# A change to a kernel

A Trainium2 kernel in raw Bass for eight cores. Each change is traced through the code before it is run; then its result is given, and at the end why.

## The inputs

From the reference program:

~~~python
kernel_name = 'mk_decoder_preln_d1_seqx_r8_0b6122'
~~~

The reference program's inputs, by name, type and shape, before any split over the cores:

~~~text
x: float32 [4, 256, 128]
ctx_1024: float32 [4, 1601, 128]
L0_attn_P_q: float32 [16, 128, 64]
L0_attn_P_k: float32 [16, 128, 64]
L0_attn_P_v: float32 [16, 128, 64]
L0_attn_P_o: float32 [16, 128, 64]
L0_xattn_Wq: float32 [128, 1024]
L0_xattn_bq: float32 [1024]
L0_xattn_Wk: float32 [128, 1024]
L0_xattn_bk: float32 [1024]
L0_xattn_Wv: float32 [128, 1024]
L0_xattn_bv: float32 [1024]
L0_xattn_Wo: float32 [1024, 128]
L0_xattn_bo: float32 [128]
L0_xattn_ln_gamma: float32 [128]
L0_xattn_ln_beta: float32 [128]
L0_ffn_w_gate: int32 [384, 128]
L0_ffn_w_up: int32 [384, 128]
L0_ffn_w_down: int32 [128, 384]
~~~

## The kernel

This version passes the check below. Parts that the changes do not touch are left out, as marked.

~~~python
from contextlib import ExitStack
import concourse.bass as bass
from concourse import mybir
ALU = mybir.AluOpType
ACT = mybir.ActivationFunctionType
AX = mybir.AxisListType
F32 = mybir.dt.float32
F32R = mybir.dt.float32r
BF16 = mybir.dt.bfloat16
I32 = mybir.dt.int32
EPS = 1e-5
MASKED = -1e30
CORES = 8
P = 128
def decoder_layer(nc, x, mask, ctx_t, ctx_k, pq, pk, pv, po, wq, bq_t, wk_t, bk_t, wv_t, bv_t, wo, bo, gamma, beta,
                  w_gate_t, w_up_t, w_down_t, out):
    SQ, D = x.shape
    SK = ctx_t.shape[1]
    HV = pv.shape[1]
    DK = 64
    H = HV // DK
    NP = H // 2
    KT = -(-SK // P)
    KL = SK - (KT - 1) * P
    FT = KT - 1
    SKP = SK + SK % 2
    BANK = 512
    CUTS = (0, BANK, 2 * BANK, 2 * BANK + (SK - 2 * BANK) // 4 * 2, SK)
    CH = len(CUTS) - 1
    HID = w_gate_t.shape[1]
    HT = HID // P
    TEMP = 1.0 / float(DK) ** 0.5
    SHARP = float(DK) ** 0.5
    GROUPS = H // 4
    with ExitStack() as ctx:
        def sb(name, shape, dt=F32):
            return ctx.enter_context(nc.sbuf_tensor(name, shape, dt))
        def pb(name, shape):
            return ctx.enter_context(nc.psum_tensor(name, shape, F32))
        def sem(name):
            return ctx.enter_context(nc.semaphore(name))
        w_pq, w_pk, w_pv = sb("w_pq", [P, HV]), sb("w_pk", [P, HV]), sb("w_pv", [P, HV])
        w_po = sb("w_po", [P, NP, D])
        w_wq = sb("w_wq", [P, HV])
        w_wk = sb("w_wk", [P, NP, D])
        w_wv = sb("w_wv", [P, NP, D])
        w_wo = sb("w_wo", [P, NP, D])
# ... lines 48 to 51 left out
        mask_in = sb("mask_in", [P, SQ])
        ctx_raw = sb("ctx_raw", [P, SKP])
        keys_raw = sb("keys_raw", [P, KT, D])
        ident = sb("ident", [P, P])
        ident_b = sb("ident_b", [P, P], BF16)
# ... lines 57 to 63 stand in the diff
        bo_all = sb("bo_all", [P, D])
        w_vo = sb("w_vo", [P, H, D])
        gate_w, up_w = sb("gate_w", [P, HID]), sb("up_w", [P, HID])
        down_w = sb("down_w", [P, HT, D])
        ctx_hi, ctx_lo = sb("ctx_hi", [P, SKP], F32R), sb("ctx_lo", [P, SKP], F32R)
        keys_hi, keys_lo = sb("keys_hi", [P, KT, D], F32R), sb("keys_lo", [P, KT, D], F32R)
        x_in = sb("x_in", [P, 2, D])
        x1, x2 = sb("x1", [P, D]), sb("x2", [P, D])
        xn0, xn1, xn2 = sb("xn0", [P, 2, D]), sb("xn1", [P, D]), sb("xn2", [P, D])
# ... lines 73 to 82 stand in the diff
        mx, mx3, nb, ebias = sb("mx", [P, H, CH]), sb("mx3", [P, H]), sb("nb", [P, H]), sb("ebias", [P, H])
        spare = sb("spare", [P, 1])
        sums, sum1, rsum = sb("sums", [P, H, CH]), sb("sum1", [P, H]), sb("rsum", [P, H])
        probs = sb("probs", [P, 2, SK])
        pt_hi, pt_lo = sb("pt_hi", [P, 2, KT, 2, P], F32R), sb("pt_lo", [P, 2, KT, 2, P], F32R)
# ... lines 88 to 91 left out
            return room[:, start:start + NP * n].rearrange("p (c n) -> p c n", n=n)
        qs_hi, qs_lo = pairs_at(0, P), pairs_at(NP * P, P)
        ks_hi, ks_lo = pairs_at(2 * NP * P, SQ), pairs_at(2 * NP * P + NP * SQ, SQ)
# ... lines 95 to 103 stand in the diff
        ps_z, ps_y = ps_zy[:, 0, :], ps_zy[:, 1, :]
        x_got, mask_got = sem("x_got"), sem("mask_got")
        pq_got, pk_got, pv_got, po_got = sem("pq_got"), sem("pk_got"), sem("pv_got"), sem("po_got")
        wq_got, wk_got, wv_got, wo_got = sem("wq_got"), sem("wk_got"), sem("wv_got"), sem("wo_got")
        ctx_got, keys_got = sem("ctx_got"), sem("keys_got")
# ... lines 109 to 115 stand in the diff
        dve_step, pool_step = sem("dve_step"), sem("pool_step")
        var_done, rstd_done = sem("var_done"), sem("rstd_done")
        xn0_done, xt0_mm, warm_done, xt0_dve = sem("xn0_done"), sem("xt0_mm"), sem("warm_done"), sem("xt0_dve")
# ... lines 119 to 132 stand in the diff
        g1_done = sem("g1_done")
        t_mm, t_done = sem("t_mm"), sem("t_done")
        qf_mm, qfhi_done, qflo_done = sem("qf_mm"), sem("qfhi_done"), sem("qflo_done")
        s_mm, ebias_done, exp_done = sem("s_mm"), sem("ebias_done"), sem("exp_done")
        pt_mm, pthi_done, ptlo_done = sem("pt_mm"), sem("pthi_done"), sem("ptlo_done")
        av_mm, z_cp, zlast_cp, y_mm, y_added = (sem(n) for n in ("av_mm", "z_cp", "zlast_cp", "y_mm", "y_added"))
        gate_mm, up_mm, gate_done, hact_done, down_mm = (sem(n) for n in ("gate_mm", "up_mm", "gate_done", "hact_done",
                                                                           "down_mm"))
        fin_done, out_put = sem("fin_done"), sem("out_put")
        block = ctx.enter_context(nc.Block())
        QF_PARTS = [(0, 0, 1), (1, 0, 1), (0, 1, 3), (1, 1, 3), (0, 4, 4), (1, 4, 4)]
        def qf_bank(part):
            return ps_t[part][:, :] if part < 2 else ps_zy[:, part % 2, :]
        def qf_part(part):
            a, p0, n = QF_PARTS[part]
            src = qf_bank(part)[:, 0:n * P].rearrange("p (c n) -> p c n", n=P)
            heads = slice(2 * p0 + a, 2 * (p0 + n - 1) + a + 1, 2)
            return src, qf_hi[:, heads, :], qf_lo[:, heads, :]
        def qf_parts_for(h):
            return max(i + 1 for i, (a, p0, n) in enumerate(QF_PARTS) if a == h % 2 and p0 <= h // 2 < p0 + n)
        def logit_bank(g):
# ... lines 154 to 172 stand in the diff
        def group_tiles(g):
            return range(4 * g, min(4 * g + 4, KT))
        def tile_keys(i):
            return P if i < FT else KL
        def turned_group(u, g):
            j, a, n = u // 2, u % 2, tile_keys(4 * g)
            tiles = slice(group_tiles(g).start, group_tiles(g).stop)
            src = ps_t[g % 2][0:n, 0:len(group_tiles(g)) * P].rearrange("p (i q) -> p i q", q=P)
            return src, pt_hi[0:n, j % 2, tiles, a, :], pt_lo[0:n, j % 2, tiles, a, :]
        def chunks_for(g):
            return min(c + 1 for c in range(CH) if CUTS[c + 1] >= min((4 * g + 4) * P, SK))
        @block.sync
        def _(sp):
            def load(s, dst, src):
                sp.dma_start(dst, src).then_inc(s, 16)
# ... lines 188 to 200 stand in the diff
            load(rows_got, gamma_all[:, :], gamma.partition_broadcast(P))
            load(rows_got, beta_all[:, :], beta.partition_broadcast(P))
            load(ffn_got, gate_int[:, :], w_gate_t)
            load(ffn_got, up_int[:, :], w_up_t)
            load(ffn_got, down_int[:, :, :], w_down_t.rearrange("(c p) d -> p c d", p=P))
# ... lines 206 to 209 left out
        def _(pool):
            steps = [0]
            def then(ins):
                steps[0] += 1
                ins.then_inc(pool_step, 1)
                pool.wait_ge(pool_step, steps[0])
# ... lines 216 to 219 left out
            then(pool.memset(nhalf[:, :], -0.5))
            then(pool.memset(ident[:, :], 0.0))
            pool.affine_select(out=ident[:, :], in_=ident[:, :], compare_op=ALU.not_equal, fill=1.0, base=0,
                               pattern=[[-1, P]], channel_multiplier=1).then_inc(ident_done, 1)
# ... lines 224 to 245 stand in the diff
                then(pool.tensor_copy(bq_heads[rows, a:a + 1], bq_c[rows, 0:1]))
# ... lines 247 to 270 stand in the diff
                                    ALU.mult))
            half = NP // 2
            while half:
                ins = pool.tensor_tensor(bv_wo[:, 0:half, :], bv_wo[:, 0:half, :], bv_wo[:, half:2 * half, :], ALU.add)
                half //= 2
                if half:
# ... lines 277 to 287 stand in the diff
                pool.tensor_scalar(scaled, whole, 1.0 / 127.0, None, ALU.mult).then_inc(ffn_scaled, 1)
                pool.wait_ge(ffn_scaled, k + 1)
            inverse_root(2)
            inverse_root(3)
        @block.tensor
        def _(pe):
            def fold_values(first, last):
                for p in range(first, last):
                    for a in range(2):
                        rows = slice(a * DK, (a + 1) * DK)
                        mm = pe.matmul(vo_bank(p // 4, a)[:, p % 4 * P:(p % 4 + 1) * P], w_wv[rows, p, :],
                                       w_wo[rows, p, :], start=True, stop=True)
                    mm.then_inc(fold_mm, 1)
            def value_bias(room):
                pe.wait_ge(bv_done, 1)
                pe.matmul(room, ones[:, :], bv_wo[:, 0, :], start=True, stop=True).then_inc(bo_mm, 1)
            def keep_warm(n, bank):
# ... lines 305 to 320 stand in the diff
            def self_q(n):
                for p in range(4 * n, 4 * n + 4):
                    mm = pe.matmul(ps_t[n][:, (p % 4) * P:(p % 4 + 1) * P], w_pq[:, p * P:(p + 1) * P], xt0[:, 0:P],
                                   start=True, stop=True)
                mm.then_inc(qs_mm, 1)
            def self_k(n):
                for p in range(2 * n, 2 * n + 2):
                    dst, cols = ps_s[:, n, (p % 2) * SQ:(p % 2 + 1) * SQ], slice(p * P, (p + 1) * P)
                    pe.matmul(dst, pk_hi[:, cols], xs_hi, start=True, stop=False)
                    pe.matmul(dst, pk_hi[:, cols], xs_lo, start=False, stop=False)
                    mm = pe.matmul(dst, pk_lo[:, cols], xs_hi, start=False, stop=True)
                mm.then_inc(ks_mm, 1)
            def logits(g):
                banks = logit_bank(g)
                for a in range(2):
                    mask_logits(banks[:, a])
                for j in range(2):
                    p = 2 * g + j
                    for q, k, last in ((qs_hi, ks_hi, False), (qs_hi, ks_lo, False), (qs_lo, ks_hi, j == 1)):
                        for a in range(2):
                            rows = slice(a * DK, (a + 1) * DK)
# ... lines 342 to 356 stand in the diff
            pe.wait_ge(xt0_dve, 1)
            self_q(0)
            self_q(1)
            pe.wait_ge(pkhi_done, 1)
            pe.wait_ge(xslo_done, 2)
            pe.wait_ge(pklo_done, 1)
            self_k(0)
# ... lines 364 to 417 stand in the diff
            for a in range(2):
# ... lines 419 to 431 stand in the diff
                                   start=True, stop=True)
                mm.then_inc(qc_mm, 1)
            def fold_queries(part):
                a, p0, n = QF_PARTS[part]
                rows = slice(a * DK, (a + 1) * DK)
                for j in range(n):
                    mm = pe.matmul(qf_bank(part)[:, j * P:(j + 1) * P], w_wk[rows, p0 + j, :], q_c[rows, p0 + j, :],
                                   start=True, stop=True)
                mm.then_inc(qf_mm, 1)
            def bk_share(first, last, bank):
                for p in range(first, last):
                    mm = pe.matmul(bank[:, 2 * (p - first):2 * (p - first) + 2], q_c[:, p, :], bk_heads[:, p, :],
                                   start=True, stop=True)
                mm.then_inc(t_mm, 1)
# ... lines 446 to 474 left out
            def weigh(j, first, last):
                if first == 0 < last:
                    pe.wait_ge(ptlo_done, TG * (2 * j + 2) - 1)
                    if j == 0:
                        pe.wait_ge(qflo_done, 5)
                        pe.wait_ge(t_done, 2)
                        pe.wait_ge(keys_split, 2)
                    else:
                        pe.wait_ge(z_cp, j)
                if first < last == AV_STEPS:
                    pe.wait_ge(ptlo_done, TG * (2 * j + 2))
                for s in range(first, last):
                    mm = context_sum(j, s, ps_z[:, 0:2 * P], s == 0, s == AV_STEPS - 1)
                    if s == AV_STEPS - 1:
# ... lines 489 to 495 stand in the diff
                                   start=True, stop=True)
                mm.then_inc(y_mm, 1)
            AV_STEPS = 3 * KT
# ... lines 499 to 505 stand in the diff
            cross_q(0, 4, ps_s[:, CH - 1, :])
            pe.wait_ge(ctx_split, 2)
            for c in FIRST_ORDER:
                if c == CH - 1:
# ... lines 510 to 512 left out
            bk_share(0, 4, ps_t[0][:, :])
            pe.wait_ge(vo_cp, 4)
# ... lines 515 to 518 left out
            for u in range(H):
# ... lines 520 to 523 left out
                if u + 1 < H:
# ... lines 525 to 537 left out
                        pe.wait_ge(qflo_done, 4)
                        fold_queries(4)
                    if u == 1:
# ... lines 541 to 554 stand in the diff
                        value_bias(ps_y[:, 0:P])
                    if u % 2 == 0 and u >= 4:
                        project(u // 2 - 2)
# ... lines 558 to 587 left out
            pe.transpose(ps_t[0][:, 0:P], xn2[:, :], ident[:, :]).then_inc(xt_mm, 1)
# ... lines 589 to 596 left out
            for c in range(HT):
                pe.wait_ge(hact_done, c + 1)
                mm = pe.matmul(ps_t[1][:, 0:P], h_act[:, c, :], down_w[:, c, :], start=(c == 0), stop=(c == HT - 1))
            mm.then_inc(down_mm, 1)
        @block.scalar
        def _(act):
            def copy_vo(first, last, a):
                bank = vo_bank(first // 4, a)
# ... lines 605 to 616 stand in the diff
                cols = slice(k * HV // 2, (k + 1) * HV // 2)
                act.activation(pk_hi[:, cols], w_pk[:, cols], ACT.Copy).then_inc(pkhi_done, 1)
            def round_q(n):
                act.wait_ge(qs_mm, n + 1)
                act.activation(qs_hi[:, 4 * n:4 * n + 4, :], ps_t[n][:, :].rearrange("p (c n) -> p c n", n=P),
                               ACT.Copy, scale=SHARP).then_inc(qshi_done, 1)
            def round_k(n):
# ... lines 624 to 676 stand in the diff
            def cross_bias(p, src):
                act.activation(q_c[:, p, :], src, ACT.Identity, bias=bq_c[:, p:p + 1]).then_inc(qc_act, 1)
            def round_queries(part):
                act.wait_ge(qf_mm, part + 1)
                src, hi, _lo = qf_part(part)
                if part < 2:
                    act.activation(hi, src, ACT.Identity, bias=kq_bias[:, part:part + 1]).then_inc(qfhi_done, 1)
                else:
                    act.activation(hi, src, ACT.Copy).then_inc(qfhi_done, 1)
            act.wait_ge(wqk_cp, 1)
            round_queries(0)
            round_queries(1)
            act.wait_ge(qc_mm, 1)
# ... lines 690 to 701 stand in the diff
                    act.wait_ge(ebias_done, u + 1)
                    if u >= 2:
                        act.wait_ge(pt_mm, TG * (u - 1))
                w = chunk_width(c)
                act.activation(probs[:, u % 2, CUTS[c]:CUTS[c + 1]], ps_s[:, c, 0:w], ACT.Exp,
                               bias=ebias[:, u:u + 1], scale=TEMP,
                               accum_out=sums[:, u, c:c + 1]).then_inc(exp_done, 1)
            def round_turned(u, g):
# ... lines 710 to 713 left out
                src, hi, _lo = turned_group(u, g)
                act.activation(hi, src, ACT.Copy).then_inc(pthi_done, 1)
            def copy_z(j):
# ... lines 717 to 719 left out
                act.activation(z_sb[:, j % 2, :, :], ps_z[:, 0:2 * P].rearrange("p (a n) -> p a n", a=2),
                               ACT.Copy).then_inc(z_cp, 1)
            exps(0, 0)
            round_queries(3)
            for u in range(H):
# ... lines 725 to 733 left out
                if u == 0:
                    round_queries(4)
# ... lines 736 to 745 stand in the diff
            copy_z(NP - 2)
            act.wait_ge(spare_done, 2)
            act.activation(spare[:, :], spare[:, :], ACT.Silu).then_inc(spare_done, 1)
            for c in range(HT):
                act.wait_ge(gate_mm, c + 1)
                act.activation(h_gate[:, c, :], ps_s[:, c, 0:P], ACT.Silu).then_inc(gate_done, 1)
        @block.vector
        def _(dve):
            steps = [0]
            def mark(ins):
                steps[0] += 1
                ins.then_inc(dve_step, 1)
                return steps[0]
            def then(ins):
                dve.wait_ge(dve_step, mark(ins))
            def moments(tiles):
                told = [mark(dve.bn_stats(stats[:, t, :], src)) for t, src in enumerate(tiles)]
                for t in range(len(tiles)):
                    dve.wait_ge(dve_step, told[t])
# ... lines 765 to 781 left out
            dve.tensor_tensor(xs_lo[:, P:SQ], ps_s[:, 2, 0:P], xs_hi[:, P:SQ].bitcast(F32),
                              ALU.subtract).then_inc(xslo_done, 1)
            dve.wait_ge(xt0_dve, 1)
            dve.wait_ge(xshi_done, 2)
            dve.tensor_tensor(xs_lo[:, 0:P], xt0[:, :], xs_hi[:, 0:P].bitcast(F32), ALU.subtract).then_inc(xslo_done, 1)
            dve.wait_ge(pkhi_done, 1)
            dve.tensor_tensor(pk_lo[:, 0:HV // 2], w_pk[:, 0:HV // 2], pk_hi[:, 0:HV // 2].bitcast(F32),
                              ALU.subtract).then_inc(pklo_done, 1)
            def rest_q(n):
                dve.wait_ge(qshi_done, n + 1)
                dve.scalar_tensor_tensor(out=qs_lo[:, 4 * n:4 * n + 4, :],
                                         in0=ps_t[n][:, :].rearrange("p (c n) -> p c n", n=P), scalar=SHARP,
                                         in1=qs_hi[:, 4 * n:4 * n + 4, :].bitcast(F32), op0=ALU.mult,
                                         op1=ALU.subtract).then_inc(qslo_done, 1)
            def rest_k(n):
                dve.wait_ge(kshi_done, n + 1)
                dve.tensor_tensor(ks_lo[:, 2 * n:2 * n + 2, :], ps_s[:, n, :].rearrange("p (c n) -> p c n", n=SQ),
                                  ks_hi[:, 2 * n:2 * n + 2, :].bitcast(F32), ALU.subtract).then_inc(kslo_done, 1)
            def maxima_self(g, a):
# ... lines 801 to 806 stand in the diff
            rest_k(1)
            maxima_self(0, 0)
# ... lines 809 to 860 stand in the diff
            normalise(1, [x1[:, :]], [xn1[:, :]], xn_done)
            def start_sums():
                dve.wait_ge(bo_mm, 1)
                dve.wait_ge(rows_got, 48)
                dve.tensor_tensor(bo_all[:, :], ps_y[:, 0:P], bo_row[:, :], ALU.add).then_inc(bo_done, 1)
                dve.wait_ge(xn_done, 1)
                dve.tensor_tensor(xb[:, :], x1[:, :], beta_all[:, :], ALU.add)
                dve.wait_ge(bo_done, 1)
                dve.tensor_tensor(y[:, :], bo_all[:, :], xn1[:, :], ALU.add).then_inc(y_added, 1)
            dve.wait_ge(xt_mm, 1)
            dve.tensor_copy(xt1[:, :], ps_t[0][:, 0:P]).then_inc(xt_cp, 1)
            def query_rest(part):
                src, hi, lo = qf_part(part)
                dve.wait_ge(qfhi_done, part + 1)
                if part < 2:
                    dve.scalar_tensor_tensor(out=lo, in0=src, scalar=kq_bias[:, part:part + 1], in1=hi.bitcast(F32),
                                             op0=ALU.add, op1=ALU.subtract).then_inc(qflo_done, 1)
                else:
                    dve.tensor_tensor(lo, src, hi.bitcast(F32), ALU.subtract).then_inc(qflo_done, 1)
            def copy_share(k, first, last, bank):
# ... lines 881 to 884 left out
                dve.tensor_scalar(t_bk8[:, heads], share, TEMP, None, ALU.mult).then_inc(t_done, 1)
            def maximum(u, c):
                dve.wait_ge(s_mm, CH * u + (FIRST_ORDER.index(c) if u == 0 else c) + 1)
# ... lines 888 to 890 left out
            def exp_bias(u):
                third = mark(maximum(u, CH - 2 if u > 0 else FIRST_ORDER[CH - 2]))
                maximum(u, CH - 1)
                dve.wait_ge(dve_step, third)
                if u == 8:
                    dve.wait_ge(t_done, 2)
                three = mark(first_maxima(u))
                if u == 0:
# ... lines 899 to 908 stand in the diff
                if g == 0 and a == 0 and j >= 2:
                    dve.wait_ge(av_mm, j - 1)
                src, hi, lo = turned_group(u, g)
                dve.tensor_tensor(lo, src, hi.bitcast(F32), ALU.subtract).then_inc(ptlo_done, 1)
            def sum_weights(j):
                dve.wait_ge(exp_done, CH * (2 * j + 2))
                heads = slice(2 * j, 2 * j + 2)
                return dve.tensor_reduce(sum1[:, heads], sums[:, heads, :], AX.X, ALU.add)
            def inverse_weights(j):
                heads = slice(2 * j, 2 * j + 2)
# ... lines 919 to 1005 left out
    rows = x.shape[1] // 2
# ... lines 1007 to 1010 left out
    heads = a["L0_attn_P_q"].shape[0]
# ... lines 1012 to 1033 left out
    for core in range(CORES):
# ... lines 1035 to 1055 left out
~~~

## The check

Each version is built for the chip and then run in the instruction-level simulator with its race detector on. The run must end, and the outputs must be finite and agree with the reference within bounds. A version can fail by a data race, a semaphore race, a deadlock, NaN or inf, wrong values, a read of memory that it has not written, or a refusal by the build. The simulator fills memory that was never written with NaN and refuses most reads of bytes that still belong to an earlier tile.

## Change 1, to the kernel above

~~~diff
--- before.py
+++ after.py
@@ -57,7 +57,6 @@
         mask_b = sb("mask_b", [P, 2, SQ], BF16)
         warm = sb("warm", [P, P], BF16)
         nhalf = sb("nhalf", [P, 2])
-        head_ones = sb("head_ones", [P, 2])
         bk_heads, bq_heads = sb("bk_heads", [P, NP, 2]), sb("bq_heads", [P, 2])
         wq_turned, w_qk, kq_bias = sb("wq_turned", [P, P]), sb("w_qk", [P, 2, P]), sb("kq_bias", [P, 2])
         bv_wo, ones = sb("bv_wo", [P, NP, D]), sb("ones", [P, P])
@@ -73,10 +72,9 @@
         xt0, xt1, xt2 = sb("xt0", [P, P]), sb("xt1", [P, P]), sb("xt2", [P, P])
         stats, mv, var, rstd = sb("stats", [P, 2, 6]), sb("mv", [P, 2, 2]), sb("var", [P, 2]), sb("rstd", [P, 2])
         y, fin = sb("y", [P, D]), sb("fin", [P, D])
-        qs_own, ks_own = sb("qs_own", [P, NP, P]), sb("ks_own", [P, NP, P])
-        nmx, sums_s, rsum_s = sb("nmx", [P, H]), sb("sums_s", [P, H]), sb("rsum_s", [P, H])
+        nmx, sums_s = sb("nmx", [P, H]), sb("sums_s", [P, H])
         xb = sb("xb", [P, D])
-        gap, e_diag, w_diag = sb("gap", [P, H]), sb("e_diag", [P, H]), sb("w_diag", [P, H])
+        e_diag, e_pick = sb("e_diag", [P, H]), sb("e_pick", [P, 2, P])
         q_c = sb("q_c", [P, NP, P])
         qf_hi, qf_lo = sb("qf_hi", [P, H, P], F32R), sb("qf_lo", [P, H, P], F32R)
         t_bk, t_bk8 = sb("t_bk", [P, H]), sb("t_bk8", [P, H])
@@ -95,9 +93,9 @@
         room_lo = pt_lo[:, :, :, :, :].rearrange("p r i a n -> p (r i a n)")
         pk_hi, pk_lo = (room_lo[:, k * HV:(k + 1) * HV] for k in range(2))
         xs_hi, xs_lo = (room_lo[:, 2 * HV + k * SQ:2 * HV + (k + 1) * SQ] for k in range(2))
-        qk_prod = probs[:, 1, 0:HV].rearrange("p (c n) -> p c n", c=NP)
         o_self = probs[:, 0, 0:HV]
         o_self_t = probs[:, 1, 0:HV].rearrange("p (c n) -> p c n", c=NP)
+        e_self = [probs[:, i // 2, HV + i % 2 * SQ:HV + (i % 2 + 1) * SQ] for i in range(4)]
         ps_s = pb("ps_s", [P, 4, 512])
         ps_t = [pb("ps_t0", [P, 512]), pb("ps_t1", [P, 512])]
         ps_zy = pb("ps_zy", [P, 2, 512])
@@ -109,7 +107,7 @@
         bias_got, rows_got, ffn_got = sem("bias_got"), sem("rows_got"), sem("ffn_got")
         ident_done, identb_done = sem("ident_done"), sem("identb_done")
         mask_done = sem("mask_done")
-        ones_done, pad_done, bk_done, bv_done = sem("ones_done"), sem("pad_done"), sem("bk_done"), sem("bv_done")
+        pad_done, bk_done, bv_done = sem("pad_done"), sem("bk_done"), sem("bv_done")
         ctxhi_done, ctx_split, keyshi_done, keys_split = (sem(n) for n in ("ctxhi_done", "ctx_split", "keyshi_done",
                                                                             "keys_split"))
         ffn_scaled, spare_done = sem("ffn_scaled"), sem("spare_done")
@@ -119,14 +117,11 @@
         xn_done, xt_mm, xt_cp = sem("xn_done"), sem("xt_mm"), sem("xt_cp")
         qs_mm, ks_mm, qshi_done, qslo_done, kshi_done, kslo_done = (sem(n) for n in ("qs_mm", "ks_mm", "qshi_done",
                                                                                      "qslo_done", "kshi_done", "kslo_done"))
-        qsown_done, ksown_done = sem("qsown_done"), sem("ksown_done")
         pkhi_done, pklo_done, pklo_pool = sem("pkhi_done"), sem("pklo_done"), sem("pklo_pool")
         xshi_done, xslo_done = sem("xshi_done"), sem("xslo_done")
-        prod_done, logit_mm, nmax_done, es_done = sem("prod_done"), sem("logit_mm"), sem("nmax_done"), sem("es_done")
-        diag_mm, gap_done, ediag_done = sem("diag_mm"), sem("gap_done"), sem("ediag_done")
-        vs_mm, os_done, ot_mm, ot_cp, ot_cp_dve, ys_mm, x1_done = (sem(n) for n in ("vs_mm", "os_done", "ot_mm", "ot_cp",
-                                                                                     "ot_cp_dve", "ys_mm", "x1_done"))
-        fold_last = sem("fold_last")
+        logit_mm, nmax_done, es_done, picked = sem("logit_mm"), sem("nmax_done"), sem("es_done"), sem("picked")
+        vs_mm, os_done, ot_mm, ot_cp, ys_mm, x1_done = (sem(n) for n in ("vs_mm", "os_done", "ot_mm", "ot_cp", "ys_mm",
+                                                                         "x1_done"))
         wqt_mm, wqt_cp, wqk_mm, wqk_cp = sem("wqt_mm"), sem("wqt_cp"), sem("wqk_mm"), sem("wqk_cp")
         fold_mm, vo_cp, bo_mm, bo_done = sem("fold_mm"), sem("vo_cp"), sem("bo_mm"), sem("bo_done")
         qc_mm, qc_act, qc_dve = sem("qc_mm"), sem("qc_act"), sem("qc_dve")
@@ -154,19 +149,18 @@
             banks = (ps_zy[:, :, :], ps_s[:, 0:2, :], ps_s[:, 2:4, :], ps_zy[:, :, :])[g]
             return banks.rearrange("p a (j n) -> p a j n", j=2)
         def turned_bank(g):
-            return (ps_s[:, 2, :], ps_s[:, 3, :], ps_t[0][:, :], ps_zy[:, 0, :])[g]
+            return (ps_s[:, 0, :], ps_s[:, 1, :], ps_s[:, 3, :], ps_t[0][:, :])[g]
         def up_bank(c):
             return (ps_s[:, 3, :], ps_z, ps_y)[c]
         def vo_bank(n, a):
-            return (ps_s[:, 1 + a, :], ps_zy[:, a, :])[n]
+            return (ps_s[:, a, :], ps_zy[:, a, :])[n]
         def y_last(a):
             return (ps_z, ps_s[:, 2, :])[a][:, 0:P]
         def chunk_width(c):
             return CUTS[c + 1] - CUTS[c]
-        WARM, LEAD_WARM, TURN_WARM = 44, 6, 24
-        DIAG = ps_s[:, 0, 0:H], ps_s[:, 1, 0:H]
-        Y_SELF = ps_s[:, 0, 0:P]
-        WQ_TURN = ps_s[:, 1, 0:P]
+        WARM, LEAD_WARM, LOGIT_WARM, VALUE_WARM, TURN_WARM = 36, 8, 16, 12, 24
+        Y_SELF = ps_s[:, 2, 0:P]
+        WQ_TURN = ps_t[1][:, 0:P]
         FIRST_ORDER = (2, 0, 1, 3)
         TAIL_WARM = 22
         TG = -(-KT // 4)
@@ -188,13 +182,16 @@
             load(x_got, x_in[:, :, :], x.rearrange("(t p) d -> p t d", p=P))
             load(pk_got, w_pk[:, :], pk)
             load(mask_got, mask_in[:, :], mask)
+            load(pv_got, w_pv[:, :], pv)
             load(bias_got, bq_c[:, :], bq_t)
             load(bias_got, bk_c[:, :], bk_t)
             load(bias_got, bv_c[:, :], bv_t)
-            load(pv_got, w_pv[:, :], pv)
             load(ctx_got, ctx_raw[:, 0:SK], ctx_t)
+            load(wq_got, w_wq[:, :], wq)
+            load(po_got, w_po[:, :, :], po.rearrange("(c p) d -> p c d", p=P))
+            load(wv_got, w_wv[:, :, :], wv_t)
             load(wo_got, w_wo[:, :, :], wo.rearrange("(c p) d -> p c d", p=P))
-            load(wv_got, w_wv[:, :, :], wv_t)
+            load(wk_got, w_wk[:, :, :], wk_t)
             load(keys_got, keys_raw[:, 0:FT, :], ctx_k[0:FT * P].rearrange("(i p) d -> p i d", p=P))
             load(keys_got, keys_raw[0:KL, FT, :], ctx_k[FT * P:SK])
             load(rows_got, bo_row[:, :], bo.partition_broadcast(P))
@@ -224,22 +221,18 @@
             pool.wait_ge(ident_done, 1)
             pool.tensor_copy(ident_b[:, :], ident[:, :]).then_inc(identb_done, 1)
             pool.wait_ge(identb_done, 1)
+            then(pool.memset(bk_heads[:, :, :], 0.0))
+            then(pool.memset(bq_heads[:, :], 0.0))
+            pool.memset(ctx_raw[:, SK:SKP], 0.0).then_inc(pad_done, 1)
+            pool.wait_ge(pad_done, 1)
             inverse_root(0, 2)
-            pool.wait_ge(mask_got, 16)
-            pool.tensor_copy(mask_b[:, :, :], mask_in[:, :].unsqueeze(1).broadcast_to([P, 2, SQ])).then_inc(mask_done, 1)
-            pool.wait_ge(mask_done, 1)
             pool.wait_ge(pkhi_done, 2)
             pool.tensor_tensor(pk_lo[:, HV // 2:HV], w_pk[:, HV // 2:HV], pk_hi[:, HV // 2:HV].bitcast(F32),
                                ALU.subtract).then_inc(pklo_pool, 1)
             pool.wait_ge(pklo_pool, 1)
-            then(pool.memset(head_ones[:, :], 0.0))
-            then(pool.memset(head_ones[0:DK, 0:1], 1.0))
-            pool.memset(head_ones[DK:P, 1:2], 1.0).then_inc(ones_done, 1)
-            pool.wait_ge(ones_done, 1)
-            then(pool.memset(bk_heads[:, :, :], 0.0))
-            then(pool.memset(bq_heads[:, :], 0.0))
-            pool.memset(ctx_raw[:, SK:SKP], 0.0).then_inc(pad_done, 1)
-            pool.wait_ge(pad_done, 1)
+            pool.wait_ge(mask_got, 16)
+            pool.tensor_copy(mask_b[:, :, :], mask_in[:, :].unsqueeze(1).broadcast_to([P, 2, SQ])).then_inc(mask_done, 1)
+            pool.wait_ge(mask_done, 1)
             pool.wait_ge(bias_got, 48)
             for a in range(2):
                 rows = slice(a * DK, (a + 1) * DK)
@@ -247,24 +240,17 @@
             then(pool.tensor_copy(bk_heads[0:DK, :, 0], bk_c[0:DK, :]))
             pool.tensor_copy(bk_heads[DK:P, :, 1], bk_c[DK:P, :]).then_inc(bk_done, 1)
             pool.wait_ge(bk_done, 1)
-            for k in range(2):
-                half = slice(k * NP // 2, (k + 1) * NP // 2)
-                pool.wait_ge(kslo_done, 2 * k + 2)
-                pool.tensor_tensor(ks_own[:, half, :], ks_hi[:, half, 0:P].bitcast(F32),
-                                   ks_lo[:, half, 0:P].bitcast(F32), ALU.add).then_inc(ksown_done, 1)
-                pool.wait_ge(ksown_done, k + 1)
-            for k in range(2):
-                half = slice(k * NP // 2, (k + 1) * NP // 2)
-                pool.wait_ge(qsown_done, k + 1)
-                pool.tensor_tensor(qk_prod[:, half, :], qs_own[:, half, :], ks_own[:, half, :],
-                                   ALU.mult).then_inc(prod_done, 1)
-                pool.wait_ge(prod_done, k + 1)
             pool.wait_ge(ctxhi_done, 1)
             for k, cols in enumerate((slice(0, 2 * BANK), slice(2 * BANK, SKP))):
                 pool.tensor_tensor(ctx_lo[:, cols], ctx_raw[:, cols], ctx_hi[:, cols].bitcast(F32),
                                    ALU.subtract).then_inc(ctx_split, 1)
                 pool.wait_ge(ctx_split, k + 1)
             inverse_root(1)
+            for k, (rows, tiles) in enumerate(((P, slice(0, FT)), (KL, slice(FT, KT)))):
+                pool.wait_ge(keyshi_done, k + 1)
+                pool.tensor_tensor(keys_lo[0:rows, tiles, :], keys_raw[0:rows, tiles, :],
+                                   keys_hi[0:rows, tiles, :].bitcast(F32), ALU.subtract).then_inc(keys_split, 1)
+                pool.wait_ge(keys_split, k + 1)
             then(pool.memset(ones[:, :], 1.0))
             pool.wait_ge(wo_got, 16)
             then(pool.tensor_tensor(bv_wo[:, :, :], w_wo[:, :, :], bv_c[:, :].unsqueeze(2).broadcast_to([P, NP, D]),
@@ -277,11 +263,6 @@
                     then(ins)
             ins.then_inc(bv_done, 1)
             pool.wait_ge(bv_done, 1)
-            for k, (rows, tiles) in enumerate(((P, slice(0, FT)), (KL, slice(FT, KT)))):
-                pool.wait_ge(keyshi_done, k + 1)
-                pool.tensor_tensor(keys_lo[0:rows, tiles, :], keys_raw[0:rows, tiles, :],
-                                   keys_hi[0:rows, tiles, :].bitcast(F32), ALU.subtract).then_inc(keys_split, 1)
-                pool.wait_ge(keys_split, k + 1)
             pool.wait_ge(ffn_got, 48)
             for k, (scaled, whole) in enumerate(((gate_w[:, :], gate_int[:, :]), (up_w[:, :], up_int[:, :]),
                                                  (down_w[:, :, :], down_int[:, :, :]))):
@@ -305,16 +286,16 @@
                 for _k in range(n):
                     pe.matmul(bank, ident_b[:, :], mask_b[:, :, :].rearrange("p j n -> p (j n)"), start=True,
                               stop=True)
-            def stay_warm(n):
+            def stay_warm(n, bank):
                 for _k in range(n):
-                    pe.matmul(ps_t[1][:, 0:P], warm[:, :], warm[:, :], start=True, stop=True)
+                    pe.matmul(bank[:, 0:P], warm[:, :], warm[:, :], start=True, stop=True)
             pe.wait_ge(warm_done, 1)
-            stay_warm(WARM)
+            stay_warm(WARM, ps_t[1])
             pe.wait_ge(ident_done, 1)
             for t in range(2):
                 pe.wait_ge(xn0_done, t + 1)
                 pe.transpose(ps_s[:, 3 - t, 0:P], xn0[:, t, :], ident[:, :]).then_inc(xt0_mm, 1)
-            stay_warm(LEAD_WARM)
+            stay_warm(LEAD_WARM, ps_t[1])
             def mask_logits(bank):
                 pe.matmul(bank.rearrange("p j n -> p (j n)"), ident_b[:, :],
                           mask_b[:, :, :].rearrange("p j n -> p (j n)"), start=True, stop=False)
@@ -342,15 +323,9 @@
                             mm = pe.matmul(banks[:, a, j, :], q[rows, p, :], k[rows, p, :], start=False, stop=last)
                             if last:
                                 mm.then_inc(logit_mm, 1)
-            def diagonal(k):
-                pe.wait_ge(ones_done, 1)
-                pe.wait_ge(prod_done, k + 1)
-                for p in range(k * NP // 2, (k + 1) * NP // 2):
-                    mm = pe.matmul(DIAG[k][:, 2 * p:2 * p + 2], qk_prod[:, p, :], head_ones[:, :], start=True, stop=True)
-                mm.then_inc(diag_mm, 1)
             def values(n):
+                pe.wait_ge(pv_got, 16)
                 pe.wait_ge(qslo_done, n + 1)
-                pe.wait_ge(qsown_done, n + 1)
                 pe.matmul(ps_t[n][:, :], xt0[:, :], w_pv[:, n * BANK:(n + 1) * BANK], start=True,
                           stop=True).then_inc(vs_mm, 1)
             pe.wait_ge(pq_got, 16)
@@ -364,54 +339,50 @@
             self_k(1)
             pe.wait_ge(pklo_pool, 1)
             self_k(2)
+            self_k(3)
             pe.wait_ge(mask_done, 1)
             pe.wait_ge(qslo_done, 1)
             pe.wait_ge(kslo_done, 1)
             logits(0)
-            self_k(3)
             pe.wait_ge(kslo_done, 2)
             logits(1)
             pe.wait_ge(qslo_done, 2)
             pe.wait_ge(kslo_done, 4)
             logits(2)
-            pe.wait_ge(pv_got, 16)
             values(0)
-            values(1)
+            stay_warm(LOGIT_WARM, ps_t[1])
             pe.wait_ge(es_done, 4)
             logits(3)
-            pe.wait_ge(es_done, 8)
             pe.wait_ge(wq_got, 16)
             pe.transpose(WQ_TURN, w_wq[:, 0:P], ident[:, :]).then_inc(wqt_mm, 1)
-            diagonal(0)
+            pe.wait_ge(es_done, 8)
+            stay_warm(VALUE_WARM, ps_s[:, 1, :])
             pe.wait_ge(wqt_cp, 1)
-            diagonal(1)
+            values(1)
+            def turn_self(c):
+                return pe.transpose(turned_bank(c // 2)[:, (c % 2) * P:(c % 2 + 1) * P], o_self[:, c * P:(c + 1) * P],
+                                    ident[:, :])
+            def project_self(c):
+                return pe.matmul(Y_SELF, o_self_t[:, c, :], w_po[:, c, :], start=(c == 0), stop=(c == NP - 1))
+            for g in range(2):
+                pe.wait_ge(os_done, g + 1)
+                turn_self(2 * g)
+                turn_self(2 * g + 1).then_inc(ot_mm, 1)
+            pe.wait_ge(wv_got, 16)
+            pe.wait_ge(wo_got, 16)
+            pe.wait_ge(ot_cp, 2)
+            fold_values(0, 4)
             pe.wait_ge(po_got, 16)
-            def turn_self(g):
-                pe.wait_ge(os_done, g + 1)
-                for c in range(2 * g, 2 * g + 2):
-                    mm = pe.transpose(turned_bank(g)[:, (c % 2) * P:(c % 2 + 1) * P],
-                                      o_self[:, c * P:(c + 1) * P], ident[:, :])
-                mm.then_inc(ot_mm, 1)
-            def project_self(g):
-                if g < GROUPS - 1:
-                    pe.wait_ge(ot_cp, g + 1)
-                else:
-                    pe.wait_ge(ot_cp_dve, 1)
-                for c in range(2 * g, 2 * g + 2):
-                    mm = pe.matmul(Y_SELF, o_self_t[:, c, :], w_po[:, c, :], start=(c == 0), stop=(c == NP - 1))
-                return mm
             pe.wait_ge(es_done, 12)
-            turn_self(0)
-            turn_self(1)
-            pe.wait_ge(gap_done, 1)
-            project_self(0)
-            project_self(1)
-            turn_self(2)
-            project_self(2)
+            for c in range(4):
+                project_self(c)
+            pe.wait_ge(os_done, 3)
+            turn_self(4)
+            turn_self(5).then_inc(ot_mm, 1)
+            pe.wait_ge(ot_cp, 3)
+            project_self(4)
+            project_self(5)
             pe.wait_ge(es_done, H)
-            turn_self(3)
-            mm = project_self(3)
-            mm.then_inc(ys_mm, 1)
             pe.wait_ge(wqt_cp, 1)
             pe.wait_ge(wk_got, 16)
             pe.wait_ge(bk_done, 1)
@@ -419,13 +390,16 @@
                 rows = slice(a * DK, (a + 1) * DK)
                 pe.matmul(ps_zy[:, a, 0:P], wq_turned[rows, :], w_wk[rows, 0, :], start=True, stop=True)
             pe.matmul(ps_y[:, P:P + 2], w_wk[:, 0, :], bq_heads[:, :], start=True, stop=True).then_inc(wqk_mm, 1)
-            pe.wait_ge(wo_got, 16)
-            pe.wait_ge(wv_got, 16)
-            pe.wait_ge(gap_done, 2)
-            fold_values(0, 4)
+            for c in range(NP - 2, NP):
+                pe.wait_ge(os_done, c - 2)
+                turn_self(c).then_inc(ot_mm, 1)
+            for c in range(NP - 2, NP):
+                pe.wait_ge(ot_cp, c - 2)
+                mm = project_self(c)
+            mm.then_inc(ys_mm, 1)
             pe.wait_ge(wqk_cp, 1)
-            fold_values(4, 5)
-            stay_warm(TURN_WARM)
+            fold_values(4, NP)
+            stay_warm(TURN_WARM, ps_t[1])
             def cross_q(first, last, bank):
                 for p in range(first, last):
                     mm = pe.matmul(bank[:, (p - first) * P:(p - first + 1) * P], w_wq[:, p * P:(p + 1) * P], xt1[:, :],
@@ -489,7 +463,7 @@
                         mm.then_inc(av_mm, 1)
             def project(j):
                 pe.wait_ge(z_cp, j + 1)
-                pe.wait_ge(vo_cp, 5)
+                pe.wait_ge(vo_cp, 4)
                 pe.wait_ge(y_added, j + 1)
                 for a in range(2):
                     mm = pe.matmul(ps_y[:, a * P:(a + 1) * P], z_sb[:, j % 2, a, :], w_vo[:, 2 * j + a, :],
@@ -499,7 +473,6 @@
             AV_CUTS = (0, 3, 6, 18, 18, 21, 25, AV_STEPS, AV_STEPS)
             pe.wait_ge(xn_done, 1)
             pe.transpose(ps_t[0][:, 0:P], xn1[:, :], ident[:, :]).then_inc(xt_mm, 1)
-            fold_values(5, NP - 1)
             pe.wait_ge(xt_cp, 1)
             for a in range(2):
                 pe.matmul(qf_bank(a)[:, 0:P], w_qk[:, a, :], xt1[:, :], start=True, stop=True).then_inc(qf_mm, 1)
@@ -541,14 +514,8 @@
                         pe.wait_ge(qflo_done, 5)
                         bk_share(4, NP, ps_z)
                     turn(u, 2)
-                    if u == 0:
-                        for a in range(2):
-                            rows = slice(a * DK, (a + 1) * DK)
-                            pe.matmul(ps_y[:, a * P:(a + 1) * P], w_wv[rows, NP - 1, :], w_wo[rows, NP - 1, :],
-                                      start=True, stop=True).then_inc(fold_last, 1)
-                            pe.wait_ge(fold_last, a + 1)
                     if u == 1:
-                        pe.wait_ge(vo_cp, 5)
+                        pe.wait_ge(vo_cp, 4)
                         fold_queries(5)
                     if u == 3:
                         pe.wait_ge(qflo_done, len(QF_PARTS))
@@ -605,12 +572,7 @@
                 act.activation(w_vo[:, slice(2 * first + a, 2 * last + a - 1, 2), :],
                                bank[:, 0:(last - first) * P].rearrange("p (c n) -> p c n", n=P),
                                ACT.Copy).then_inc(vo_cp, 1)
-            def load(s, dst, src):
-                act.dma_start(dst, src).then_inc(s, 16)
-            load(pq_got, w_pq[:, :], pq)
-            load(po_got, w_po[:, :, :], po.rearrange("(c p) d -> p c d", p=P))
-            load(wq_got, w_wq[:, :], wq)
-            load(wk_got, w_wk[:, :, :], wk_t)
+            act.dma_start(w_pq[:, :], pq).then_inc(pq_got, 16)
             act.wait_ge(spare_done, 1)
             act.activation(spare[:, :], spare[:, :], ACT.Exp).then_inc(spare_done, 1)
             def round_keys_weight(k):
@@ -624,53 +586,33 @@
                 act.wait_ge(ks_mm, n + 1)
                 act.activation(ks_hi[:, 2 * n:2 * n + 2, :], ps_s[:, n, :].rearrange("p (c n) -> p c n", n=SQ),
                                ACT.Copy).then_inc(kshi_done, 1)
-            def keep_q(n):
-                act.wait_ge(qslo_done, n + 1)
-                act.activation(qs_own[:, 4 * n:4 * n + 4, :], ps_t[n][:, :].rearrange("p (c n) -> p c n", n=P),
-                               ACT.Copy, scale=SHARP).then_inc(qsown_done, 1)
             def exp_self(g, i):
                 act.wait_ge(nmax_done, 2 * g + i // 2 + 1)
-                logit = logit_bank(g)[:, i // 2, i % 2, :]
-                act.activation(logit, logit, ACT.Exp, bias=nmx[:, 4 * g + i:4 * g + i + 1],
+                if g > 0:
+                    act.wait_ge(picked, 4 * (g - 1) + i + 1)
+                act.activation(e_self[i], logit_bank(g)[:, i // 2, i % 2, :], ACT.Exp, bias=nmx[:, 4 * g + i:4 * g + i + 1],
                                accum_out=sums_s[:, 4 * g + i:4 * g + i + 1]).then_inc(es_done, 1)
-            def exp_diagonal(k):
-                heads = slice(k * H // 2, (k + 1) * H // 2)
-                act.wait_ge(gap_done, k + 1)
-                act.activation(e_diag[:, heads], gap[:, heads], ACT.Exp).then_inc(ediag_done, 1)
             act.wait_ge(xt0_mm, 2)
             act.activation(xs_hi[:, P:SQ], ps_s[:, 2, 0:P], ACT.Copy).then_inc(xshi_done, 1)
             act.wait_ge(xt0_dve, 1)
             act.activation(xs_hi[:, 0:P], xt0[:, :], ACT.Copy).then_inc(xshi_done, 1)
             act.wait_ge(pk_got, 16)
             round_keys_weight(0)
+            round_keys_weight(1)
             round_q(0)
-            round_keys_weight(1)
             round_k(0)
             round_q(1)
-            round_k(1)
-            round_k(2)
-            keep_q(0)
-            for i in range(4):
-                exp_self(0, i)
-            round_k(3)
-            keep_q(1)
-            for i in range(4):
-                exp_self(1, i)
-            for i in range(4):
-                exp_self(2, i)
-            exp_diagonal(0)
-            for i in range(3):
-                exp_self(3, i)
-            exp_diagonal(1)
-            exp_self(3, 3)
-            for g in range(GROUPS - 1):
-                act.wait_ge(ot_mm, g + 1)
-                act.activation(o_self_t[:, 2 * g:2 * g + 2, :],
-                               turned_bank(g)[:, 0:2 * P].rearrange("p (c n) -> p c n", n=P),
-                               ACT.Copy).then_inc(ot_cp, 1)
+            for n in range(1, 4):
+                round_k(n)
+            for g in range(GROUPS):
+                for i in range(4):
+                    exp_self(g, i)
             act.wait_ge(wqk_mm, 1)
             act.activation(w_qk[:, :, :], ps_zy[:, :, 0:P], ACT.Copy)
             act.activation(kq_bias[:, :], ps_y[:, P:P + 2], ACT.Copy).then_inc(wqk_cp, 1)
+            act.wait_ge(keys_got, 32)
+            for rows, tiles in ((P, slice(0, FT)), (KL, slice(FT, KT))):
+                act.activation(keys_hi[0:rows, tiles, :], keys_raw[0:rows, tiles, :], ACT.Copy).then_inc(keyshi_done, 1)
             act.wait_ge(fold_mm, 4)
             copy_vo(0, 4, 0)
             copy_vo(0, 4, 1)
@@ -690,12 +632,9 @@
             act.wait_ge(bias_got, 48)
             for p in range(4):
                 cross_bias(p, ps_s[:, CH - 1, p * P:(p + 1) * P])
-            act.wait_ge(fold_mm, NP - 1)
-            copy_vo(4, NP - 1, 0)
-            copy_vo(4, NP - 1, 1)
-            act.wait_ge(keys_got, 32)
-            for rows, tiles in ((P, slice(0, FT)), (KL, slice(FT, KT))):
-                act.activation(keys_hi[0:rows, tiles, :], keys_raw[0:rows, tiles, :], ACT.Copy).then_inc(keyshi_done, 1)
+            act.wait_ge(fold_mm, NP)
+            copy_vo(4, NP, 0)
+            copy_vo(4, NP, 1)
             round_queries(2)
             def exps(u, c):
                 if c == 0:
@@ -736,10 +675,6 @@
                 round_turned(u, 2)
                 if u + 1 < H:
                     exps(u + 1, 0)
-                if u == 0:
-                    act.wait_ge(fold_last, 2)
-                    act.activation(w_vo[:, H - 2:H, :], ps_y[:, 0:2 * P].rearrange("p (a n) -> p a n", a=2),
-                                   ACT.Copy).then_inc(vo_cp, 1)
                 if u == 1:
                     round_queries(5)
             round_turned(H - 1, 3)
@@ -801,6 +736,29 @@
                 dve.wait_ge(logit_mm, 2 * g + a + 1)
                 cols = slice(4 * g + 2 * a, 4 * g + 2 * a + 2)
                 dve.tensor_reduce(nmx[:, cols], logit_bank(g)[:, a], AX.X, ALU.max, negate=True).then_inc(nmax_done, 1)
+            def pick_own(h):
+                dve.wait_ge(es_done, h + 1)
+                if h >= 2:
+                    dve.wait_ge(picked, h - 1)
+                dve.scalar_tensor_tensor(out=e_pick[:, h % 2, :], in0=e_self[h % 4][:, 0:P], scalar=1.0,
+                                         in1=ident[:, :], op0=ALU.mult, op1=ALU.mult,
+                                         accum_out=e_diag[:, h:h + 1]).then_inc(picked, 1)
+            def weigh_value(h):
+                dve.wait_ge(picked, h + 1)
+                return dve.tensor_scalar(o_self[:, h * DK:(h + 1) * DK], ps_t[h // 8][:, h % 8 * DK:(h % 8 + 1) * DK],
+                                         e_diag[:, h:h + 1], sums_s[:, h:h + 1], ALU.mult, ALU.mult)
+            def weigh_values(heads):
+                for h in heads:
+                    pick_own(h)
+                dve.wait_ge(vs_mm, heads[0] // 8 + 1)
+                for h in heads:
+                    ins = weigh_value(h)
+                ins.then_inc(os_done, 1)
+            def copy_turned(n, first, last):
+                dve.wait_ge(ot_mm, n)
+                cols = slice(first % 2 * P, ((last - 1) % 2 + 1) * P)
+                dve.tensor_copy(o_self_t[:, first:last, :],
+                                turned_bank(first // 2)[:, cols].rearrange("p (c n) -> p c n", n=P)).then_inc(ot_cp, 1)
             rest_q(0)
             rest_k(0)
             rest_q(1)
@@ -809,52 +767,26 @@
             maxima_self(0, 1)
             rest_k(2)
             rest_k(3)
-            for g in range(1, GROUPS):
+            for g in range(1, GROUPS - 1):
                 maxima_self(g, 0)
                 maxima_self(g, 1)
-            def invert_sums(heads):
-                dve.wait_ge(es_done, heads.stop)
-                return mark(dve.reciprocal(rsum_s[:, heads], sums_s[:, heads]))
-            def weights(heads, inverted):
-                dve.wait_ge(ediag_done, heads.start // 8 + 1)
-                dve.wait_ge(dve_step, inverted)
-                return mark(dve.tensor_tensor(w_diag[:, heads], e_diag[:, heads], rsum_s[:, heads], ALU.mult))
-            def diagonal_gap(k):
-                heads = slice(k * H // 2, (k + 1) * H // 2)
-                dve.wait_ge(diag_mm, k + 1)
-                dve.wait_ge(nmax_done, GROUPS * (k + 1))
-                dve.tensor_tensor(gap[:, heads].rearrange("p (g a j) -> p g a j", a=2, j=2),
-                                  DIAG[k][:, heads].rearrange("p (g j a) -> p g a j", a=2, j=2),
-                                  nmx[:, heads].rearrange("p (g a j) -> p g a j", a=2, j=2),
-                                  ALU.add).then_inc(gap_done, 1)
-            def weigh_values(g, weighed):
-                dve.wait_ge(vs_mm, g // 2 + 1)
-                dve.wait_ge(dve_step, weighed)
-                dve.tensor_tensor(o_self[:, g * 256:(g + 1) * 256].rearrange("p (h k) -> p h k", k=DK),
-                                  ps_t[g // 2][:, g % 2 * 256:(g % 2 + 1) * 256].rearrange("p (h k) -> p h k", k=DK),
-                                  w_diag[:, 4 * g:4 * g + 4].unsqueeze(2).broadcast_to([P, 4, DK]),
-                                  ALU.mult).then_inc(os_done, 1)
+            weigh_values(range(4))
             dve.wait_ge(ctx_got, 16)
             dve.wait_ge(pad_done, 1)
             dve.tensor_copy(ctx_hi[:, :], ctx_raw[:, :]).then_inc(ctxhi_done, 1)
+            maxima_self(GROUPS - 1, 0)
+            maxima_self(GROUPS - 1, 1)
             dve.wait_ge(wqt_mm, 1)
             dve.tensor_copy(wq_turned[:, :], WQ_TURN).then_inc(wqt_cp, 1)
-            diagonal_gap(0)
-            inverted = invert_sums(slice(0, 8))
-            weighed = weights(slice(0, 8), inverted)
-            weigh_values(0, weighed)
-            weigh_values(1, weighed)
-            diagonal_gap(1)
-            inverted = invert_sums(slice(8, 12))
-            weighed = weights(slice(8, 12), inverted)
-            weigh_values(2, weighed)
-            inverted = invert_sums(slice(12, H))
-            weighed = weights(slice(12, H), inverted)
-            weigh_values(3, weighed)
-            g = GROUPS - 1
-            dve.wait_ge(ot_mm, GROUPS)
-            dve.tensor_copy(o_self_t[:, 2 * g:2 * g + 2, :],
-                            turned_bank(g)[:, 0:2 * P].rearrange("p (c n) -> p c n", n=P)).then_inc(ot_cp_dve, 1)
+            weigh_values(range(4, 8))
+            copy_turned(1, 0, 2)
+            copy_turned(2, 2, 4)
+            weigh_values(range(8, 12))
+            copy_turned(3, 4, 6)
+            weigh_values(range(12, 14))
+            weigh_values(range(14, H))
+            copy_turned(4, NP - 2, NP - 1)
+            copy_turned(5, NP - 1, NP)
             dve.wait_ge(ys_mm, 1)
             dve.tensor_tensor(x1[:, :], Y_SELF, x_in[:, 0, :], ALU.add).then_inc(x1_done, 1)
             dve.wait_ge(x1_done, 1)
@@ -899,10 +831,10 @@
                     copy_share(0, 0, 4, ps_t[0][:, :])
                     dve.wait_ge(t_done, 1)
                 dve.wait_ge(dve_step, three)
-                then(dve.scalar_tensor_tensor(out=nb[:, u:u + 1], in0=mx[:, u, CH - 1:CH], scalar=mx3[:, u:u + 1],
-                                              in1=t_bk[:, u:u + 1], op0=ALU.max, op1=ALU.add))
-                dve.scalar_tensor_tensor(out=ebias[:, u:u + 1], in0=nb[:, u:u + 1], scalar=-TEMP,
-                                         in1=t_bk8[:, u:u + 1], op0=ALU.mult, op1=ALU.add).then_inc(ebias_done, 1)
+                then(dve.tensor_scalar(nb[:, u:u + 1], mx[:, u, CH - 1:CH], mx3[:, u:u + 1], t_bk[:, u:u + 1], ALU.max,
+                                       ALU.add))
+                dve.tensor_scalar(ebias[:, u:u + 1], nb[:, u:u + 1], -TEMP, t_bk8[:, u:u + 1], ALU.mult,
+                                  ALU.add).then_inc(ebias_done, 1)
             def rest_turned(u, g):
                 j, a = u // 2, u % 2
                 dve.wait_ge(pthi_done, TG * u + g + 1)
~~~

### Trace

1. Diff in order:
 - Buffers: `head_ones`, `qs_own`, `ks_own`, `rsum_s`, `gap`, `w_diag` go; `e_pick` [P,2,P] comes.
 - Views: `qk_prod` goes; `e_self[0..3]` lie in `probs` at columns HV and up.
 - Semaphores: `picked` comes; `ones_done`, `qsown_done`, `ksown_done`, `prod_done`, `diag_mm`, `gap_done`, `ediag_done`, `ot_cp_dve`, `fold_last` go.
 - Banks: `turned_bank` is now ps_s 0, ps_s 1, ps_s 3, ps_t[0]; `vo_bank(0,a)` is ps_s a; Y_SELF is ps_s 2; WQ_TURN is ps_t[1].
 - Loads: wq, po and wk move to the SP queue.
 - Pool: memsets, mask and the keys split are reordered; the product work goes.
 - PE: new order of `values`, turns, projections and folds.
 - ACT: `exp_self` writes `e_self`; the turned copies go; keys rounding comes earlier; `copy_vo(4, NP)`.
 - DVE: `pick_own`, `weigh_value`, `copy_turned`; `exp_bias` uses `tensor_scalar`.

2. Sizes. The `QF_PARTS` entries cover pairs 0..7, so NP = 8, H = 16, HV = 1024, GROUPS = 4. SQ is 256, since two halves of P are sliced. `e_self` spans columns 1024..1535 of each `probs` row. Does that fit within SK? `weigh` uses tile groups up to 3 (`round_turned(H - 1, 3)`), so KT is at least 13 and SK exceeds 1536. It fits, and `o_self` / `o_self_t` stop at 1024, so nothing overlaps.

3. Reuse of `e_self`. Head 4 writes slot 0 after `act.wait_ge(picked, 4 * (g - 1) + i + 1)`, which is picked >= 1, after head 0 was read. Head 15 waits for picked >= 12, head 11. On `e_pick`, head 2 waits for picked >= 1, which clears the earlier write of buffer 0. Closed both ways.

4. Does `pick_own` have its inputs? It waits for `es_done` >= h+1. `ident` is ordered through the PE, which waited for `ident_done` before the transposes that lead to the logits. With in0 = e and in1 = identity, the accumulator sums e times the identity over 128 columns: `e_diag[:, h]` is exp(own logit - max). All inputs are SBUF operands from partition 0.

5. Deadlock check over the exps. ACT head 4 needs picked 1, from `weigh_values(range(4))`; the picks need `es_done` 1..4 only, and the weighing needs `vs_mm` 1, issued before `logits(3)`. DVE then takes `maxima_self(3, ·)`, needing `logit_mm` 7 and 8 after PE's `es_done` 4. `wqt_mm` needs `wq_got` only. PE waits for `es_done` 8; heads 4..7 need picked 1..4, already given. `values(1)` needs `wqt_cp`, given before `weigh_values(range(4, 8))`. Heads 8..11 need picked 5..8. No cycle appears.

6. Banks before the turns. `stay_warm(LOGIT_WARM, ps_t[1])` overwrites Q half 1 after `qslo_done` 2. WQ_TURN follows it on PE and is copied before `values(1)`. `stay_warm(VALUE_WARM, ps_s[:, 1, :])` follows `es_done` 8, the last reads of group 1. `logits(3)` enters ps_zy after `es_done` 4. These close.

7. Banks of the turns. c = 0,1 go to ps_s 0 and c = 2,3 to ps_s 1. `fold_values(0, 4)` overwrites both only after `ot_cp` 2. Y_SELF in ps_s 2 and turns 4,5 in ps_s 3 come after `es_done` 12. The w_qk products enter ps_zy after `es_done` 16, and folds 4..7 after `wqk_cp`. `fold_mm` reaches 8 for ACT's `wait_ge(fold_mm, NP)`. `vo_cp` totals 4, matching its waits.

8. c = 6 and c = 7 both land in ps_t[0], columns 0:128 and 128:256. PE writes c = 7 after `os_done` 5. DVE's increment to 5 comes from `weigh_values(range(14, H))`, and the next DVE work is `copy_turned(4, 6, 7)`, which needs only `ot_mm` 4, given after c = 6. Can the copy of columns 0:128 meet the write of 128:256? No printed wait orders them: the write needs `os_done` 5 and the copy needs `ot_mm` 4. The Trainium skill's PSUM page says two engines in one bank and quadrant at once collide even at disjoint columns. The bytes are disjoint, so this is an overlap that depends on timing, and it stays open.

9. The arithmetic of the new weighing. The old path was `reciprocal(rsum_s, sums_s)`, then `w_diag = e_diag * rsum_s`, then value times `w_diag`. That is v * e / S.

10. The new path is `dve.tensor_scalar(o_self..., ps_t..., e_diag[:, h:h + 1], sums_s[:, h:h + 1], ALU.mult, ALU.mult)`. That is (v * e) * S. Is `sums_s` inverted anywhere? Its only printed writer is `accum_out=sums_s[...]` in `exp_self`, a plain sum of exponentials. The reciprocal was deleted together with `rsum_s`, and no `ALU.divide` stands in its place.

11. Magnitude for one head. The row maximum contributes exp(0) = 1, so S lies between 1 and the 256 columns. The result is too large by S squared: for S = 10 the head's output is 100 times its due. Could a later step cancel it? `project_self` is linear with w_po, and x1 = Y_SELF + x_in. The factor differs by row and head, and x is added unscaled, so the following normalisation cannot remove it. x1 also feeds `xb` directly. The values stay finite.

12. Remaining places. `exp_bias`: tensor_scalar gives max(mx, mx3) + t_bk, then nb * -TEMP + t_bk8, the same formulas as before; `then` orders the two. `copy_turned(5, 7, 8)` takes columns 128:256, as written by c = 7. Heads 8..15 read ps_t[1], and `TURN_WARM` overwrites it only after `os_done` 5. On Pool, `bk_heads` and `bq_heads` are zeroed before being filled. `pad_done` precedes the DVE copy of `ctx_raw`. `keys_split` waits for `keyshi_done`, which ACT gives after `wqk_mm`, and nothing before that on PE needs the split. No second arithmetic fault appears.

13. Weighing. The missing inversion in step 10 is certain on every schedule. The ps_t[0] overlap in step 8 touches disjoint columns and depends on timing, so it ranks second, although it would be met first if flagged. The forecast is a run that ends with finite but wrong outputs, because self-attention is multiplied by its softmax sum instead of divided by it.

Verdict before the run: it gives wrong values (chance of passing: 3 in 100).

### Result

The version failed with a data race.

~~~text
PsumBankConflict: PSUM bank conflict (core 0): PE WRITE(ps_t0) and the earlier DVE READ(ps_t0) both use PSUM bank 4, partitions 0-31, and nothing orders them: the earlier instruction is DVE instruction #65 and engine PE is only synchronized with DVE instructions through #64.
Prior Instruction I-1996 : DVE TensorCopy out=[dt.float32@probs_set+2369:[[3202, 128], [1, 128]]] in=[dt.float32@ps_t0_set:[[512, 128], [1, 128]]]  update:S[ot_cp]++1
Current Instruction I-374 :  PE Matmult out=[dt.float32@ps_t0_set+128:[[512, 128], [1, 128]]] in=[dt.float32@ident_set:[[128, 128], [1, 128]], dt.float32@probs_set+896:[[3202, 128], [1, 128]]] start_tensor_calc=True stop_tensor_calc=True is_transpose=True tile_size=(128, 128) tile_position=(0, 0)  update:S[ot_mm]++1
~~~

## Trying a fix

Step 8 found this: PE's transpose of c = 7 into ps_t0+128 meets DVE #65, the `ot_cp` copy, while PE knows DVE only through #64. PE must wait for `ot_cp` 4 before it. Steps 9 to 11 add the inversion of `sums_s` missing from `weigh_value`.

~~~diff
--- before.py
+++ after.py
@@ -393,4 +393,5 @@
             for c in range(NP - 2, NP):
                 pe.wait_ge(os_done, c - 2)
+                pe.wait_ge(ot_cp, c - 3)
                 turn_self(c).then_inc(ot_mm, 1)
             for c in range(NP - 2, NP):
@@ -751,4 +752,6 @@
                 for h in heads:
                     pick_own(h)
+                cols = slice(heads.start, heads.stop)
+                then(dve.reciprocal(sums_s[:, cols], sums_s[:, cols]))
                 dve.wait_ge(vs_mm, heads[0] // 8 + 1)
                 for h in heads:
~~~

For c = 7 the new wait is `ot_cp` 4, given by the copy that needs only `ot_mm` 4 from c = 6, so no cycle arises. The reciprocal follows every pick's `es_done` wait, touches each head once and is awaited through `dve_step`, making the factor e / S. Risks are an order that rests on left-out lines, such as reuse of the `ps_s` banks by the cross logits, and a fault hidden behind this one. Chance of passing: 85 in 100.

The patched version passed the check.

The run confirms that the wait for `ot_cp` 4 removes the reported conflict and that the values agree with the reference; it was not run on a chip. The patch cures the fault. It gives up the overlap of the c = 7 transpose with the copy of c = 6, and it puts back a DVE reciprocal, awaited in each of the five `weigh_values` calls. A second bank, such as `ps_t[1]`, free after `os_done` 5, would keep that overlap. Neither hunk was tested alone, so the need for the reciprocal rests on the arithmetic.

## Why change 1 failed

The Trainium skill's PSUM page gives the rule: two different engines may not use one bank and one 32-partition quadrant at once, even at disjoint columns. A wait for the weighing of head 15 does not cover the DVE instruction issued after it. Before the change `turn_self(3)` turned both blocks before its single `ot_mm` increment, and one DVE copy followed.

The second fault has its own rule: a softmax weight is e / S, and before the change `reciprocal` into `rsum_s` supplied the 1 / S.

A chip would be harmed when the copy and the transpose overlap, by a collision error and wrong read data. The transpose is released when the weighing of head 15 completes, and the copy is the next DVE instruction, so an overlap is likely; this was not run.

The trace in hindsight. Step 8 found the exact pair, and its statement "No printed wait orders them" was right. It then left the point "open" because the bytes are disjoint, although the page it cited says that disjoint columns still collide.

Step 13 made the error: "depends on timing, so it ranks second, although it would be met first if flagged". It did not settle whether the detector needs an actual overlap. The check runs with its race detector on, and a missing order is a property of the waits: `os_done` 5 does not cover the next DVE instruction. The conflict also comes in the middle of the kernel, before any output is compared.

Steps 9 to 11 read the code correctly: multiplying by `sums_s` gives v·e·S. No run shows that result by itself, since the conflict stopped the failing version first. The patched version inverts `sums_s` in place before the weighing, and its outputs agree with the reference.

Step 2 credits tile group 3 to `weigh`, but the quoted line is `round_turned(H - 1, 3)`. The conclusion holds: the row of 3202 in the message gives SK = 1601.

To carry over. When a paired transpose and its copy are split into single blocks that stay in one PSUM bank, check that the second write waits for the copy of the first, and count an unordered pair of two engines on one bank and quadrant as a failure even when the columns are disjoint.
